# Attention pipeline: the slot schedule of the value products, output evacuation, fold and residual add across TensorE, ScalarE and VectorE

A Trainium2 kernel in raw Bass, reviewed for correctness before it was run.

## The reference

~~~python
import numpy as np
import jax
import jax.numpy as jnp
def _softmax(x, axis=-1):
    return jax.nn.softmax(x, axis=axis)
def _gelu(x):
    return jax.nn.gelu(x, approximate=True)
def _silu(x):
    return jax.nn.silu(x)
def _sigmoid(x):
    return jax.nn.sigmoid(x)
def _layernorm(x, axis=-1, eps=1e-05):
    m = jnp.mean(x, axis=axis, keepdims=True)
    v = jnp.var(x, axis=axis, keepdims=True)
    return (x - m) / jnp.sqrt(v + eps)
def _scatter_add(tgt, idx, src, axis=0):
    return tgt.at[idx].add(src)
def _segment_sum(src, seg, n):
    return jax.ops.segment_sum(src, seg, n)
kernel_name = 'mk_audio_tower_d1_tok_audfeat256_r4_a49ae5'
def setup_inputs(seed: int=0):
    np.random.seed(seed)
    _w = jnp.asarray
    def _rec_inputs():
        import jax
        import jax.numpy as jnp
        _rk = jax.random.key(seed)
        x = jax.random.uniform(jax.random.fold_in(_rk, 1), (32, 4, 250), jnp.float32, 0.0, 0.999986)
        return x
    x = _rec_inputs()
    def _L0_tok_setup():
        import jax, jax.numpy as jnp
        import numpy as np
        T = 8
        key = jax.random.key(seed)
        ks = jax.random.split(key, 9)
        bs, dims, L, d = (16, 4, 512, 64)
        x = jax.random.uniform(ks[0], (bs, dims, L), dtype=jnp.float32)
        s_in = 1.0 / np.sqrt(dims)
        s_d = 1.0 / np.sqrt(d)
        W1 = jax.random.uniform(ks[1], (d, dims), minval=-s_in, maxval=s_in, dtype=jnp.float32)
        b1 = jax.random.uniform(ks[2], (d,), minval=-s_in, maxval=s_in, dtype=jnp.float32)
        W2 = jax.random.uniform(ks[3], (d, d), minval=-s_d, maxval=s_d, dtype=jnp.float32)
        b2 = jax.random.uniform(ks[4], (d,), minval=-s_d, maxval=s_d, dtype=jnp.float32)
        W3 = jax.random.uniform(ks[5], (d, dims), minval=-s_in, maxval=s_in, dtype=jnp.float32)
        b3 = jax.random.uniform(ks[6], (d,), minval=-s_in, maxval=s_in, dtype=jnp.float32)
        W4 = jax.random.uniform(ks[7], (d, d), minval=-s_d, maxval=s_d, dtype=jnp.float32)
        b4 = jax.random.uniform(ks[8], (d,), minval=-s_d, maxval=s_d, dtype=jnp.float32)
        return dict(x=x, W1=W1, b1=b1, W2=W2, b2=b2, W3=W3, b3=b3, W4=W4, b4=b4)
    _L0_tok_all = _L0_tok_setup()
    _L0_tok_in = {k: v for k, v in _L0_tok_all.items() if k in ('W1', 'b1', 'W2', 'b2', 'W3', 'b3', 'W4', 'b4')}
    del _L0_tok_all
    def _L0_attn_setup():
        import jax, jax.numpy as jnp
        import numpy as np
        EPS = 1e-05
        def _ln(x, scale):
            mu = jnp.mean(x, axis=-1, keepdims=True)
            var = jnp.var(x, axis=-1, keepdims=True)
            return (x - mu) / jnp.sqrt(var + EPS) * scale
        key = jax.random.key(seed)
        k = jax.random.split(key, 8)
        B, S, E, H = (4, 512, 64, 8)
        n_layer = 12
        x = jax.random.normal(k[0], (B, S, E), dtype=jnp.float32)
        e = jax.random.normal(k[1], (B, S, E), dtype=jnp.float32)
        p = jax.random.normal(k[2], (S, E), dtype=jnp.float32)
        W_q = 0.02 * jax.random.normal(k[3], (H, E, E), dtype=jnp.float32)
        W_k = 0.02 * jax.random.normal(k[4], (H, E, E), dtype=jnp.float32)
        W_v = 0.02 * jax.random.normal(k[5], (H, E, E), dtype=jnp.float32)
        W_o = 0.02 / np.sqrt(2 * n_layer) * jax.random.normal(k[6], (E, H * E), dtype=jnp.float32)
        gamma = jnp.ones((1, H, 1, 1), dtype=jnp.float32)
        ln_scale = jnp.ones((E,), dtype=jnp.float32)
        return {'x': x, 'e': e, 'p': p, 'ln_scale': ln_scale, 'W_q': W_q, 'W_k': W_k, 'W_v': W_v, 'W_o': W_o, 'gamma': gamma}
    _L0_attn_all = _L0_attn_setup()
    _L0_attn_in = {k: v for k, v in _L0_attn_all.items() if k in ('e', 'p', 'ln_scale', 'W_q', 'W_k', 'W_v', 'W_o', 'gamma')}
    del _L0_attn_all
    def _L0_ffn_setup():
        import jax, jax.numpy as jnp
        import numpy as np
        B, S, H, F, E, K = (8, 1024, 64, 128, 16, 2)
        EPS = 1e-05
        key = jax.random.key(seed)
        ks = jax.random.split(key, 9)
        sc = 0.02
        return {'x': jax.random.normal(ks[0], (B, S, H), dtype=jnp.float32), 'gate_w': jax.random.normal(ks[1], (H, E), dtype=jnp.float32) * sc, 'gate_b': jnp.zeros((E,), dtype=jnp.float32), 'w1': jax.random.normal(ks[2], (E, H, F), dtype=jnp.float32) * sc, 'b1': jnp.zeros((E, F), dtype=jnp.float32), 'w2': jax.random.normal(ks[3], (E, F, H), dtype=jnp.float32) * sc, 'b2': jnp.zeros((E, H), dtype=jnp.float32), 'gamma': jnp.ones((H,), dtype=jnp.float32), 'beta': jnp.zeros((H,), dtype=jnp.float32)}
    _L0_ffn_all = _L0_ffn_setup()
    _L0_ffn_in = {k: v for k, v in _L0_ffn_all.items() if k in ('gate_w', 'gate_b', 'w1', 'b1', 'w2', 'b2', 'gamma', 'beta')}
    del _L0_ffn_all
    return {'x': x, 'L0_tok_W1': _L0_tok_in['W1'], 'L0_tok_b1': _L0_tok_in['b1'], 'L0_tok_W2': _L0_tok_in['W2'], 'L0_tok_b2': _L0_tok_in['b2'], 'L0_tok_W3': _L0_tok_in['W3'], 'L0_tok_b3': _L0_tok_in['b3'], 'L0_tok_W4': _L0_tok_in['W4'], 'L0_tok_b4': _L0_tok_in['b4'], 'L0_attn_e': _L0_attn_in['e'], 'L0_attn_p': _L0_attn_in['p'], 'L0_attn_ln_scale': _L0_attn_in['ln_scale'], 'L0_attn_W_q': _L0_attn_in['W_q'], 'L0_attn_W_k': _L0_attn_in['W_k'], 'L0_attn_W_v': _L0_attn_in['W_v'], 'L0_attn_W_o': _L0_attn_in['W_o'], 'L0_attn_gamma': _L0_attn_in['gamma'], 'L0_ffn_gate_w': _L0_ffn_in['gate_w'], 'L0_ffn_gate_b': _L0_ffn_in['gate_b'], 'L0_ffn_w1': _L0_ffn_in['w1'], 'L0_ffn_b1': _L0_ffn_in['b1'], 'L0_ffn_w2': _L0_ffn_in['w2'], 'L0_ffn_b2': _L0_ffn_in['b2'], 'L0_ffn_gamma': _L0_ffn_in['gamma'], 'L0_ffn_beta': _L0_ffn_in['beta']}
def reference(x, L0_tok_W1, L0_tok_b1, L0_tok_W2, L0_tok_b2, L0_tok_W3, L0_tok_b3, L0_tok_W4, L0_tok_b4, L0_attn_e, L0_attn_p, L0_attn_ln_scale, L0_attn_W_q, L0_attn_W_k, L0_attn_W_v, L0_attn_W_o, L0_attn_gamma, L0_ffn_gate_w, L0_ffn_gate_b, L0_ffn_w1, L0_ffn_b1, L0_ffn_w2, L0_ffn_b2, L0_ffn_gamma, L0_ffn_beta):
    import jax
    import jax.numpy as jnp
    def _L0_tok_ref(x, W1, b1, W2, b2, W3, b3, W4, b4):
        import jax, jax.numpy as jnp
        import numpy as np
        T = 8
        a = jnp.einsum('bdl,od->blo', x, W1) + b1
        bs, L, d = a.shape
        zcol = jnp.zeros((bs, 1, d), a.dtype)
        shift_r = lambda v: jnp.concatenate([zcol, v[:, :-1]], axis=1)
        shift_l = lambda v: jnp.concatenate([v[:, 1:], zcol], axis=1)
        up = jnp.zeros_like(a)
        down = jnp.zeros_like(a)
        for _ in range(T):
            up = jax.nn.relu(a + shift_r(up) @ W2.T + b2)
            down = jax.nn.relu(a + shift_l(down) @ W2.T + b2)
        c = jnp.einsum('bdl,od->blo', x, W3) + b3
        miu = jax.nn.relu(c + (shift_r(up) @ W4.T + b4) + (shift_l(down) @ W4.T + b4))
        return miu
    def _L0_attn_ref(x, e, p, ln_scale, W_q, W_k, W_v, W_o, gamma):
        import jax, jax.numpy as jnp
        import numpy as np
        EPS = 1e-05
        def _ln(x, scale):
            mu = jnp.mean(x, axis=-1, keepdims=True)
            var = jnp.var(x, axis=-1, keepdims=True)
            return (x - mu) / jnp.sqrt(var + EPS) * scale
        B, S, E = x.shape
        H = W_q.shape[0]
        xn = _ln(x, ln_scale)
        Q = jnp.einsum('bse,hef->bhsf', xn, W_q)
        K = jnp.einsum('bse,hef->bhsf', xn, W_k)
        V = jnp.einsum('bse,hef->bhsf', xn, W_v)
        q2 = jnp.sum(Q * Q, axis=-1)[..., :, None]
        k2 = jnp.sum(K * K, axis=-1)[..., None, :]
        qk = jnp.einsum('bhsf,bhtf->bhst', Q, K)
        sqdist = jnp.maximum(q2 + k2 - 2.0 * qk, 0.0)
        scores = jnp.exp(-gamma * sqdist)
        out = jnp.einsum('bhst,bhtf->bhsf', scores, V)
        out = out.transpose(0, 2, 1, 3).reshape(B, S, H * E)
        return out @ W_o.T
    def _L0_ffn_ref(x, gate_w, gate_b, w1, b1, w2, b2, gamma, beta):
        import jax, jax.numpy as jnp
        import numpy as np
        B, S, H, F, E, K = (8, 1024, 64, 128, 16, 2)
        EPS = 1e-05
        gate_logits = x @ gate_w + gate_b
        topk_vals, topk_idx = jax.lax.top_k(gate_logits, K)
        topk_w = jax.nn.softmax(topk_vals, axis=-1)
        h = jax.nn.relu(jnp.einsum('bsh,ehf->bsef', x, w1) + b1)
        expert_out = jnp.einsum('bsef,efh->bseh', h, w2) + b2
        sel = jnp.take_along_axis(expert_out, topk_idx[:, :, :, None], axis=2)
        moe = jnp.sum(topk_w[..., None] * sel, axis=2)
        y = x + moe
        mu = jnp.mean(y, axis=-1, keepdims=True)
        var = jnp.var(y, axis=-1, keepdims=True)
        return (y - mu) / jnp.sqrt(var + EPS) * gamma + beta
    h = _L0_tok_ref(x, L0_tok_W1, L0_tok_b1, L0_tok_W2, L0_tok_b2, L0_tok_W3, L0_tok_b3, L0_tok_W4, L0_tok_b4)
    h = h + _L0_attn_ref(_layernorm(h, axis=-1), L0_attn_e, L0_attn_p, L0_attn_ln_scale, L0_attn_W_q, L0_attn_W_k, L0_attn_W_v, L0_attn_W_o, L0_attn_gamma)
    h = h + _L0_ffn_ref(_layernorm(h, axis=-1), L0_ffn_gate_w, L0_ffn_gate_b, L0_ffn_w1, L0_ffn_b1, L0_ffn_w2, L0_ffn_b2, L0_ffn_gamma, L0_ffn_beta)
    return h
_drawn_inputs = setup_inputs
def setup_inputs(seed=0):
    import zlib
    import numpy as np
    out = dict(_drawn_inputs(seed))
    spreads = {'L0_attn_ln_scale': (1.0, 0.2),
     'L0_attn_gamma': (1.0, 0.2),
     'L0_ffn_gate_b': (0.0, 0.1),
     'L0_ffn_b1': (0.0, 0.8),
     'L0_ffn_b2': (0.0, 0.1),
     'L0_ffn_gamma': (1.0, 0.2),
     'L0_ffn_beta': (0.0, 0.1)}
    factors = {'L0_ffn_w1': 5.306, 'L0_ffn_w2': 3.525}
    for name, (base, spread) in spreads.items():
        noise = np.random.default_rng([zlib.crc32(name.encode()), seed]).standard_normal(out[name].shape)
        drawn = base * np.exp(spread * noise) if base else spread * noise
        out[name] = jnp.asarray(drawn.astype(out[name].dtype))
    for name, factor in factors.items():
        out[name] = (out[name] * factor).astype(out[name].dtype)
    return out
~~~

## The kernel before

This version passed the check below.

Parts that the change does not touch are left out, as marked.

~~~python
from contextlib import ExitStack
import numpy as np
import concourse.bass as bass
from concourse import mybir
ALU = mybir.AluOpType
ACT = mybir.ActivationFunctionType
AX = mybir.AxisListType
F32 = mybir.dt.float32
F32R = mybir.dt.float32r
BF16 = mybir.dt.bfloat16
ds = bass.ds
B, D_IN, L = 32, 4, 250
D = 64
H = 8
E = 16
F = 128
G = 16
R = 128 // E
STEPS = 8
T = L // 2
PAIRS = B // 2
C = 2 * L
CH = 4
NCHUNK = PAIRS * CH
LANES = 4
ROUNDS = 2
LP = PAIRS // (ROUNDS * LANES)
EPS = 1e-5
BIG = 3.0e38
PARTS = 3
XROWS = PARTS * PARTS * D_IN
AROWS = XROWS + PARTS
HALF = 64
XK = HALF + AROWS
ONES2 = 1.0019378662109375
Q_ROW, ONE_ROW, K_ROW, S_ROWS = 64, 80, 96, 112
C_IDENT = 0
C_W1, C_W2, C_MS1, C_MS2 = 128, 129, 130, 131
C_IND = 132
C_II = C_IND + H
C_COLS = C_II + D
def constants():
# ... lines 43 to 53 left out
    c[:, C_II:C_II + D] = np.tile(np.eye(D), (2, 1))
# ... lines 55 to 58 left out
def build(nc, cst, xin, xparts, aw1, aw2, cw1, cw2, w24, wqT, wkT, wvT, woT, wq, wk, gam, lns,
          gw, gb, w1, b1, w2, b2, fg, fb, out):
    with ExitStack() as ctx:
        def sb(name, shape, dt=F32):
            return ctx.enter_context(nc.sbuf_tensor(name, shape, dt))
        def sem(name):
            return ctx.enter_context(nc.semaphore(name))
        def f32(ap):
            return ap.bitcast(F32)
        bank = [ctx.enter_context(nc.psum_tensor(f"bank{i}", [128, 512], F32)) for i in range(8)]
# ... lines 69 to 107 left out
        def phase(*tensors):
            with ExitStack() as scope:
                return [[scope.enter_context(nc.sbuf_tensor(f"{name}{j}", shape, dt)) for j in range(n)]
# ... lines 111 to 139 left out
        b_ln, b_inv, b_hc, b_z, b_xn, b_sum = (sem(n) for n in ("b_ln", "b_inv", "b_hc", "b_z", "b_xn", "b_sum"))
        b_xt, b_rnd, b_s1 = sem("b_xt"), sem("b_rnd"), sem("b_s1")
        b_pj, b_ev, b_red, b_gl = (sem(n) for n in ("b_pj", "b_ev", "b_red", "b_gl"))
        b_dup = [sem(f"b_dup{u}") for u in range(4)]
# ... lines 144 to 159 left out
        W_LOADS = [(wqv_sb[0:64, :, :], wqT), (wko_sb[0:64, :, :], wkT),
                   (wqv_sb[64:128, :, :], wvT), (wko_sb[64:128, :, :], woT)]
        A_LOADS = [(c_sb, cst), (aw1_sb, aw1), (aw2_sb, aw2), (cw1_sb, cw1), (cw2_sb, cw2),
                   (w24_sb, w24), (gam_sb, gam)]
        B_LOADS = [(wraw[:, 0, :], wq), (wraw[:, 1, :], wk), (lns_sb, lns), (gw_sb, gw), (gb_sb, gb),
# ... lines 165 to 196 left out
        def _(sp):
# ... lines 198 to 215 left out
            def duplicate(p, j, u):
                sp.wait_ge(b_ev, 16 * p + 9 + 2 * u)
                for a in range(2):
                    sp.dma_start(f32(m1[j][64 - 64 * a:128 - 64 * a, 2 * u + a, :]),
                                 f32(m1[j][64 * a:64 * a + 64, 2 * u + a, :])).then_inc(b_dup[u], 16)
            def step_b(p, j, old2, old, new, ln):
                if new:
                    duplicate(p, j, 0)
                    duplicate(p, j, 1)
# ... lines 225 to 238 left out
        def _(gp):
# ... lines 240 to 295 left out
            def b_scales(p):
# ... lines 297 to 318 left out
                gp.tensor_tensor(xn[:, :, :, :], z[:, :, :].unsqueeze(2).to_broadcast([T, CH, 2, D]),
                                 lns4, ALU.mult).then_inc(b_xn, 1)
            def step_b(p, j, old2, old, new, ln):
                if first_step(p):
                    b_scales(0)
                if new:
                    for k in range(8):
                        q = k % 2
# ... lines 327 to 390 left out
        def _(act):
            for dst, src in A_LOADS:
                act.dma_start(full(dst), full(src)).then_inc(ld_a, 16)
            act.wait_ge(a_table, 1)
            act.activation(spare2[:, :], spare[:, :], ACT.Relu)
            act.wait_ge(a_xin, 16)
            for dst, src in W_LOADS:
                act.dma_start(full(dst), full(src)).then_inc(ld_w, 16)
            def evac(j, i, k):
                act.wait_ge(a_mm[j], i * STEPS + k + 1)
                ps = bank[2 * j][:, 0:C].rearrange("p (b l) -> p b l", b=2)
                if k < STEPS - 1:
                    act.activation(st_a[j][:, :, 1:L + 1], ps, ACT.Relu).then_inc(a_sa[j], 1)
                else:
                    wait(act, a_c[j], i)
                    act.activation(sh0[j][0:64, :, 1:L], ps[0:64, :, 0:L - 1], ACT.Relu)
                    act.activation(sh1[j][64:128, :, 0:L - 1], ps[64:128, :, L - 2::-1], ACT.Relu)\
                        .then_inc(a_sa[j], 1)
            def body_a(i):
                for k in range(STEPS):
                    for j in range(LANES):
                        evac(j, i, k)
                for j in range(0, LANES, 2):
                    act.wait_ge(a_c[j], i + 1)
                    wait(act, a_t[j], i)
                    act.activation(miu[j][:, :], bank[2 * j][:, 0:C], ACT.Relu).then_inc(a_miu[j], 1)
                for j in range(1, LANES, 2):
                    act.wait_ge(a_t[j], i + 1)
                    act.activation(tokens_a(j, i), lane_out(j), ACT.Copy).then_inc(a_h[j], 1)
            def round_b(p, j):
                act.wait_ge(b_xt, p + 1)
                wait(act, b_s1, p)
                act.activation(rnd1[:, :], bank[0][:, 0:C], ACT.Copy).then_inc(b_rnd, 1)
                if first_step(p):
                    act.wait_ge(s_prepg, PREP_G)
                wait(act, b_sc, 16 * (p - 1))
                act.activation(s2[j][0:64, :], bank[0][0:64, 0:C], ACT.Copy).then_inc(b_rnd, 1)
            act.wait_ge(s_prepg, PREP_GA)
            for i in range(ROUNDS):
                body_a(i)
            round_b(0, 0)
            def evac_y(p, b):
                act.wait_ge(b_pv, 8 * p + 4 * b + 4)
                wait(act, b_f, p)
                act.activation(y_att[b][:, :], bank[1][:, 0:L], ACT.Copy).then_inc(b_y, 1)
            def step_b(p, j, old2, old, new, ln):
                def exps(v, c):
                    n = 2 * v + c
                    n += 16 * (p - 1)
                    act.wait_ge(b_sc, n + 1)
                    wait(act, b_pv, 8 * (p - 1) + v - 3)
                    act.activation(prob[v % PROBS][:, :, c, :], bank[5 + n % 3][0:T, 0:C].rearrange("p (h l) -> p h l", h=2),
                                   ACT.Exp).then_inc(b_exp, 1)
                def unit(k):
                    src = bank[2 + k % 3]
                    act.wait_ge(b_pj, 16 * p + k + 1)
                    if is_g(k):
                        wait(act, b_sc, 16 * (p - 1))
                        for a in range(2):
                            last = act.activation(m1[j][64 * a:64 * a + 64, k - 8 + a, :],
                                                  src[64 * a:64 * a + 64, 0:C], ACT.Copy)
                        last.then_inc(b_ev, 1)
                    elif k < 8:
                        wait(act, b_sum, 8 * p + k - 1)
                        act.activation(sq[k % 2][:, :, :], src[0:T, :].rearrange("p (h d) -> p h d", h=H), ACT.Square)\
                            .then_inc(b_ev, 1)
                    else:
                        wait(act, b_pv, 8 * (p - 1))
                        act.activation(u_sb[j][:, (k - 8) // 2, :], src[0:T, :], ACT.Copy).then_inc(b_ev, 1)
                for v in range(8):
                    if new and v == 0 and not first_step(p):
                        round_b(p, j)
                    rest = list(units(v)) if new else []
                    for c in range(2):
                        if old:
                            exps(v, c)
                        if rest:
                            unit(rest.pop(0))
                    if v == 0 and old2:
                        evac_y(p - 2, 1)
                    if v == 4 and old:
                        evac_y(p - 1, 0)
                    for k in rest:
                        unit(k)
                    if new and v == 5:
                        act.wait_ge(b_qt, p + 1)
                        wait(act, b_s2, p)
                        act.activation(rnd2[64:S_ROWS, :], bank[0][64:S_ROWS, 0:C], ACT.Copy).then_inc(b_rnd2, 1)
                    if p == PAIRS:
                        start_c(v)
            def start_c(v):
                if v == 0:
                    normed(0)
                    tokens_c(0)
                else:
                    slot_c(0, v - 1)
            def step_b_tail(p, j, old2, old, new, ln):
                if p == PAIRS + 1:
                    evac_y(p - 2, 1)
                else:
                    step_b(p, j, old2, old, new, ln)
            def tokens_c(q):
                act.wait_ge(c_xt, q + 1)
                act.activation(cs1[q % 3][:, :], bank[2][:, 0:C], ACT.Copy).then_inc(c_s1, 1)
            def normed(q):
                act.wait_ge(c_inv, 3 * q + 3)
                wait(act, c_xt, q)
                wait(act, c_half, q - 3)
                for c in range(CH):
                    last = act.activation(cxn[q % 4][:, c, :, :], h_all[:, q * CH + c, :].unsqueeze(1).to_broadcast([T, 2, D]),
                                          ACT.Identity, bias=cnb[:, 0, c:c + 1], scale=cinv[:, 0, c:c + 1])
                last.then_inc(c_hn, 1)
            def result(q):
                act.wait_ge(c_inv, 3 * (q + 4) + 3)
                wait(act, c_gres, 2 * q - 1)
                for c in range(CH):
                    last = act.activation(yz[:, 0, c, :], yt[:, c, :], ACT.Identity, bias=cnb[:, 1, c:c + 1],
                                          scale=cinv[:, 1, c:c + 1])
                last.then_inc(c_yz, 1)
            def slot_c(p, v):
                q = p - 1
                if v == 3 and valid(p - 2):
                    act.wait_ge(c_dn, 8 * (p - 2) + 8)
                    wait(act, c_y, p - 2)
                    act.activation(y_low[:, :], bank[0][:, 0:C], ACT.Copy).then_inc(c_yl, 1)
                    act.activation(y_high[:, :], bank[1][:, 0:C], ACT.Copy).then_inc(c_yh, 1)
                if v == 4 and valid(p):
                    act.wait_ge(c_gate, gate_count(p, GATE_D))
                    if p == 0:
                        act.activation(top[:, 7, :], top[:, 6, :], ACT.Exp).then_inc(c_e, 1)
                    else:
                        act.activation(top[:, 9, :], top[:, 6, :], ACT.Sigmoid, scale=-1.0)
                        act.activation(top[:, 10, :], top[:, 6, :], ACT.Sigmoid).then_inc(c_e, 1)
                for g in (2 * v, 2 * v + 1):
                    if valid(q) and g in ACT_GROUPS:
                        n = len(ACT_GROUPS) * q + ACT_GROUPS.index(g)
                        act.wait_ge(c_up, 8 * q + v + 1)
                        wait(act, c_gatep, n - 2)
                        act.activation(relu_sb[n % 3][:, :], up_bank(g)[:, 0:C], ACT.Relu, bias=b1_sb[:, g:g + 1])\
                            .then_inc(c_relu, 1)
                if v == 1 and valid(p + 1):
                    normed(p + 1)
                if v == 5 and valid(p - 3):
                    result(p - 3)
                if v == 3 and valid(p + 1):
                    tokens_c(p + 1)
                if v == 6 and valid(p):
                    act.wait_ge(c_wt, p + 1)
                    wait(act, c_gated, (G - len(ACT_GROUPS)) * (p - 1))
                    wait(act, c_gatep, len(ACT_GROUPS) * (p - 1))
                    act.activation(wb[p % 2][:, :], bank[3][:, 0:C], ACT.Copy).then_inc(c_wbs, 1)
            steps(step_b_tail)
            slot_c(0, 7)
            for p in range(1, PAIRS + 3):
                for v in range(8):
                    slot_c(p, v)
        @block.vector
        def _(dve):
# ... lines 549 to 596 left out
                        evac(j, i, k)
                    if i == 1 and k == 4:
                        dve.wait_ge(a_h[0], 1)
                        norm(0, b_ln)
                for j in range(1, LANES, 2):
                    dve.wait_ge(a_c[j], i + 1)
                    wait(dve, a_t[j], i)
                    dve.tensor_scalar(miu[j][:, :], bank[2 * j][:, 0:C], 0.0, None, ALU.max).then_inc(a_miu[j], 1)
                for j in range(0, LANES, 2):
                    dve.wait_ge(a_t[j], i + 1)
                    dve.tensor_copy(tokens_a(j, i), lane_out(j)).then_inc(a_h[j], 1)
            def norm(p, s_ln):
                norm_stats(p, s_ln)
                norm_aggr(p, s_ln)
            def norm_stats(p, s_ln):
                for c in range(CH):
                    last = dve.bn_stats(stats[:, c, :], h_all[:, ds(p * CH + c, 1), :])
                last.then_inc(s_ln, 1)
            def norm_aggr(p, s_ln):
                dve.wait_ge(s_ln, 2 * p + 1)
                wait(dve, b_xn if s_ln is b_ln else c_hn, p)
                dve.memset(spare[:, :], 0.0)
                for c in range(CH):
                    last = dve.bn_aggr(aggr[:, c, :], stats[:, c, :])
                last.then_inc(s_ln, 1)
            def stack_b(p, j):
                dve.wait_ge(b_rnd, 2 * p + 2)
                wait(dve, b_sc, 16 * (p - 1))
                dve.scalar_tensor_tensor(s1[j][:, :], f32(rnd1[:, :]), c_sb[:, C_MS1:C_MS1 + 1],
                                         bank[0][:, 0:C], ALU.mult, ALU.add).then_inc(b_s1, 1)
            weights()
            dve.wait_ge(s_prepg, PREP_GA)
            for i in range(ROUNDS):
                body_a(i)
            stack_b(0, 0)
            for j in range(LANES):
                dve.wait_ge(a_h[j], ROUNDS)
            def residual(p, k):
                rows = h_all[:, ds(p * CH, CH), :]
                part = bank[0][0:T, :].rearrange("p (c a d) -> p c a d", c=CH, a=2)[:, :, k, :]
                if k == 0:
                    dve.wait_ge(b_f, p + 1)
                    dve.tensor_tensor(z2[:, :, :], part, rows, ALU.add).then_inc(b_half, 1)
                else:
                    dve.wait_ge(b_half, p + 1)
                    dve.tensor_tensor(rows, part, z2[:, :, :], ALU.add).then_inc(b_res, 1)
            def step_b(p, j, old2, old, new, ln):
                def caps(v, hh):
                    h = (2 * v + hh) % H
                    dve.wait_ge(b_exp, 16 * (p - 1) + 2 * v + 2)
                    part = prob[v % PROBS][:, hh, :, :]
                    dve.tensor_scalar(part, part, cap_hi[0:T, h:h + 1], cap_lo[0:T, h:h + 1], ALU.min, ALU.max)\
                        .then_inc(b_cap, 1)
                def unit(k):
                    if 2 <= k < 10:
                        n = k - 2
                        if n == 0:
                            wait(dve, b_qkw, 2 * p)
                        dve.wait_ge(b_sum, 8 * p + n + 1)
                        dve.tensor_reduce(qk[:, n // 2, n % 2, :], sq2[n % 2][:, :, :], AX.X, ALU.add)\
                            .then_inc(b_red, 1)
                    if is_g(k):
                        dve.wait_ge(b_ev, 16 * p + k + 1)
                        for a in range(2):
                            rows, h = slice(64 * a, 64 * a + 64), k - 8 + a
                            last = dve.tensor_tensor(m2[j][0:64, h, :], bank[2 + k % 3][rows, 0:C],
                                                     f32(m1[j][rows, h, :]), ALU.subtract)
                        last.then_inc(b_gl, 1)
                if p == PAIRS - 1:
                    wait(dve, b_xn, PAIRS)
                    c_stats(0)
                    c_aggr(0)
                for v in range(8):
                    if new and v == 0 and not first_step(p):
                        stack_b(p, j)
                    rest = list(units(v)) if new else []
                    for c in range(2):
                        if old2 and v == 3 and c == 0:
                            residual(p - 2, 1)
                        if rest:
                            unit(rest.pop(0))
                        if old:
                            caps(v, c)
                    for k in rest:
                        unit(k)
                    if v == 2 and old2:
                        residual(p - 2, 0)
                    if new and v == 5:
                        dve.wait_ge(b_rnd2, p + 1)
                        dve.scalar_tensor_tensor(s2[j][64:S_ROWS, :], f32(rnd2[64:S_ROWS, :]),
                                                 c_sb[64:S_ROWS, C_MS2:C_MS2 + 1], bank[0][64:S_ROWS, 0:C],
                                                 ALU.mult, ALU.add).then_inc(b_s2, 1)
                    if ln and v == 0:
                        norm_stats(p + 1, b_ln)
                    if ln and v == 1:
                        norm_aggr(p + 1, b_ln)
                    if p == PAIRS:
                        start_c(v)
            def start_c(v):
                if 0 < v < 7:
                    for g in (2 * v - 2, 2 * v - 1):
                        group_c(0, g)
            def c_stats(q):
                for c in range(CH):
                    last = dve.bn_stats(stats[:, c, :], h_all[:, q * CH + c, :])
                last.then_inc(c_ln, 1)
            def c_aggr(q):
                dve.wait_ge(c_ln, 2 * q + 1)
                wait(dve, c_inv, 3 * q)
                for c in range(CH):
                    last = dve.bn_aggr(cagg[:, 0, c, :], stats[:, c, :])
                last.then_inc(c_ln, 1)
            def step_b_tail(p, j, old2, old, new, ln):
                if p == PAIRS + 1:
                    pass
                else:
                    step_b(p, j, old2, old, new, ln)
            def gate_step(p, n):
                def done(ins):
                    ins.then_inc(c_gate, 1)
                def wide(t):
                    return t.unsqueeze(2).to_broadcast([T, CH, E])
                dsc = desc[:, :].unsqueeze(1).to_broadcast([T, CH, E])
                if n == 0:
                    dve.wait_ge(c_lg, p + 1)
                else:
                    dve.wait_ge(c_gate, gate_count(p, n - 1 if n == GATE_D else n))
                if n == 0:
                    parts = bank[3][0:T, 0:CH * E].rearrange("p (c e) -> p c e", c=CH)
                    done(dve.tensor_tensor(lg[:, 0, :, :], parts, gb_sb[:, :].unsqueeze(1).to_broadcast([T, CH, E]),
                                           ALU.add))
                k, src = (0, lg[:, 0, :, :]) if n < 7 else (1, lg[:, 3, :, :])
                if n in (1, 7):
                    done(dve.tensor_reduce(top[:, 2 * k, :], src, AX.X, ALU.max))
                if n in (2, 9):
                    done(dve.tensor_tensor(lg[:, 1, :, :], src, wide(top[:, 2 * k, :]), ALU.is_equal))
                if n in (3, 10):
                    done(dve.tensor_tensor(lg[:, 5, :, :], lg[:, 1, :, :], dsc, ALU.mult))
                if n in (4, 11):
                    done(dve.tensor_reduce(top[:, 2 * k + 1, :], lg[:, 5, :, :], AX.X, ALU.max))
                if n in (5, 12):
                    done(dve.tensor_tensor(lg[:, 2 + 2 * k, :, :], lg[:, 5, :, :], wide(top[:, 2 * k + 1, :]),
                                           ALU.is_equal))
                if n == 6:
                    done(dve.scalar_tensor_tensor(lg[:, 3, :, :], lg[:, 2, :, :], -BIG, lg[:, 0, :, :],
                                                  ALU.mult, ALU.add))
                if n == 8:
                    done(dve.tensor_tensor(top[:, 6, :], top[:, 2, :], top[:, 0, :], ALU.subtract))
                if n == (13 if p == 0 else 16):
                    dve.wait_ge(c_e, p + 1)
                if n == 13:
                    done(dve.tensor_scalar(top[:, 8, :], top[:, 7, :], 1.0, None, ALU.add))
                if n == 14:
                    done(dve.reciprocal(top[:, 9, :], top[:, 8, :]))
                if n == 15:
                    done(dve.tensor_tensor(top[:, 10, :], top[:, 9, :], top[:, 7, :], ALU.mult))
                if n == 16:
                    dve.tensor_tensor(lg[:, 5, :, :], lg[:, 2, :, :], wide(top[:, 9, :]), ALU.mult)
                    done(dve.tensor_tensor(lg[:, 6, :, :], lg[:, 4, :, :], wide(top[:, 10, :]), ALU.mult))
                if n == 17:
                    wait(dve, c_wt, p)
                    first, second = (lg[:, k, :, :].unsqueeze(3).to_broadcast([T, CH, E, R]) for k in (5, 6))
                    done(dve.tensor_tensor(wtok[:, :, :, :], first, second, ALU.add))
# ... lines 760 to 787 left out
            GATE_AT = {2: (0,), 3: (1, 2, 3), 4: (4, 5, 6), 5: (7, 8, 9), 6: (10, 11), 7: (12, 16), 8: (17,)}
# ... lines 789 to 815 left out
        def _(pe):
# ... lines 817 to 886 left out
                    last = pe.transpose(bank[0][:, c * T:(c + 1) * T],
                                        xn[:, c, :, :].rearrange("p a d -> p (a d)"), ident[0:T, 0:T])
                last.then_inc(b_xt, 1)
            for i in range(ROUNDS):
                body_a(i)
            def products(p, v, jj, hh):
                b = v // 4
                pe.wait_ge(b_cap, 16 * p + 2 * v + hh + 1)
                if hh == 0:
                    if v == 0:
                        pe.wait_ge(b_ev, 16 * (p + 1))
                    if v % 4 == 0:
                        wait(pe, b_y, 2 * p + b)
                h = (2 * v + hh) % H
                for c in range(2):
                    last = pe.matmul(bank[1][64 * c:64 * c + 64, 0:L], u_sb[jj][:, 2 * b + c, h * D:(h + 1) * D],
                                     prob[v % PROBS][:, hh, c, :], start=h == 0, stop=h == H - 1)
                if hh == 1:
                    last.then_inc(b_pv, 1)
            def fold_b(p):
                pe.wait_ge(b_y, 2 * p + 2)
                for c in range(CH):
                    last = pe.transpose(bank[0][0:T, c * 128:(c + 1) * 128],
                                        y_att[c // 2][:, (c % 2) * T:(c % 2 + 1) * T], ident)
                last.then_inc(b_f, 1)
            def step_b(p, j, old2, old, new, ln):
                o = 1 - j
                def scores(v, c):
                    b, hp, n = v // 4, v % 4, 16 * (p - 1) + 2 * v + c
                    wait(pe, b_exp, n - 2)
                    if v < 4 and c == 0:
                        pe.wait_ge(b_gl, 4 * (p - 1) + hp + 1)
                        pe.wait_ge(b_dup[hp], 32 * p)
                    cols = slice((2 * b + c) * T, (2 * b + c + 1) * T)
                    ps = bank[5 + n % 3][0:T, 0:C].rearrange("p (h l) -> p h l", h=2)
                    pe.matmul(ps, s1[o][:, cols], m1[o][:, 2 * hp:2 * hp + 2, b * L:(b + 1) * L],
                              start=True, stop=False)
                    pe.matmul(ps, s2[o][:, cols], m2[o][:, 2 * hp:2 * hp + 2, b * L:(b + 1) * L],
                              start=False, stop=True).then_inc(b_sc, 1)
                def unit(k):
                    dst = bank[2 + k % 3]
                    if k < 3:
                        wait(pe, b_ev, 16 * p)
                        wait(pe, b_gl, 4 * p)
                        if first_step(p) and k == 0:
                            for n in range(LANES):
                                pe.wait_ge(a_h[n], ROUNDS)
                    elif is_g(k - 3):
                        pe.wait_ge(b_gl, 4 * p + (k - 11) // 2 + 1)
                    else:
                        pe.wait_ge(b_ev, 16 * p + k - 2)
                    if k == 0:
                        pe.wait_ge(b_s1, p + 1)
                    c, q = (k // 2, k % 2) if k < 8 else ((k - 8) // 2, 2)
                    for hi_lo, first in ((0, True), (1, False)):
                        if not is_g(k):
                            w = (wqku_hi, wqku_lo)[hi_lo]
                            last = pe.matmul(dst[0:T, :], s1[j][:, c * T:(c + 1) * T], w[:, q, :],
                                             start=first, stop=not first)
                        else:
                            w = (wg_hi, wg_lo)[hi_lo]
                            last = pe.matmul(dst[:, 0:C], w[:, (k - 8) * 64:(k - 6) * 64],
                                             s1[j][:, :], start=first, stop=not first)
                    last.then_inc(b_pj, 1)
                for v in range(8):
                    if new and v == 0 and not first_step(p):
                        tokens_b(p)
                    if old and v == 0:
                        pe.wait_ge(b_row, 32 * p)
                    rest = list(units(v)) if new else []
                    for c in range(2):
                        if old:
                            scores(v, c)
                        if rest:
                            unit(rest.pop(0))
                    for k in rest:
                        unit(k)
                    for n in (v - 2, v - 1) if v % 2 == 0 else ():
                        for hh in range(2):
                            if v == 0 and old2:
                                products(p - 2, n + 8, j, hh)
                            if v > 0 and old:
                                products(p - 1, n, o, hh)
                    if old2 and v == 1:
                        if new:
                            pe.wait_ge(b_s1, p + 1)
                        fold_b(p - 2)
                    if new and v == 5:
                        pe.wait_ge(b_qkw, 2 * p + 2)
                        wait(pe, b_res, p - 1)
                        for c in range(CH):
                            last = pe.transpose(bank[0][0:S_ROWS, c * T:(c + 1) * T], qkw[:, c, :], ident[0:T, 0:T])
                        last.then_inc(b_qt, 1)
                    if p == PAIRS:
                        start_c(v)
            def start_c(v):
                if v == 0:
                    pe.wait_ge(b_ev, 16 * PAIRS)
                    tokens_c(0)
                else:
                    slot_c(0, v - 1)
            def step_b_tail(p, j, old2, old, new, ln):
                if p == PAIRS + 1:
                    for n in (6, 7):
                        for hh in range(2):
                            products(p - 2, n, j, hh)
                else:
                    step_b(p, j, old2, old, new, ln)
            LO, HI = slice(0, 64), slice(64, 128)
            def up(q, v):
                if v == 0:
                    pe.wait_ge(c_s1, q + 1)
                for g in (2 * v, 2 * v + 1):
                    wait_read(pe, *((q, g - 4) if g >= 4 else (q - 1, g + 12)))
                for cols in (LO, HI):
                    for g, rows in ((2 * v, LO), (2 * v + 1, HI)):
                        last = pe.matmul(up_bank(g)[cols, 0:C], w1_sb[rows, g, cols], cs1[q % 3][rows, :],
                                         start=True, stop=True)
                last.then_inc(c_up, 1)
            def extra(q):
                pe.wait_ge(c_wbs, q + 1)
                for cols, part in ((LO, slice(0, L)), (HI, slice(L, C))):
                    for rows, y in ((LO, bank[0]), (HI, bank[1])):
                        pe.matmul(y[cols, part], b2f[rows, :], wb[q % 2][rows, part], start=False, stop=False,
                                  skip_group_check=True)
            def down(q, v):
                if v == 0 and q == 0:
                    pe.wait_ge(b_res, PAIRS)
                for g in (2 * v, 2 * v + 1):
                    wait_gated(pe, q, g)
                for rows, y, copied in ((LO, bank[0], c_yl), (HI, bank[1], c_yh)):
                    if v == 0:
                        wait(pe, copied, q)
                    for g, cols in ((2 * v, LO), (2 * v + 1, HI)):
                        last = pe.matmul(y[cols, 0:C], w2_sb[rows, g, :], gated[g % 8][rows, :],
                                         start=v == 0, stop=v == 7, skip_group_check=True)
                last.then_inc(c_dn, 1)
            def logits(p):
                pe.wait_ge(c_s1, p + 1)
                wait(pe, c_wbs, p)
                for c in range(CH):
                    for lo, hi in ((0, 64), (64, T)):
                        last = pe.matmul(bank[3][lo:hi, c * E:(c + 1) * E], cs1[p % 3][LO, c * T + lo:c * T + hi],
                                         gw_sb[:, :], start=True, stop=True)
                last.then_inc(c_lg, 1)
            def tokens_c(q):
                pe.wait_ge(c_hn, q + 1)
                wait(pe, c_yt, q - 3)
                for c in range(CH):
                    last = pe.transpose(bank[2][:, c * T:(c + 1) * T],
                                        cxn[q % 4][:, c, :, :].rearrange("p a d -> p (a d)"), ident[0:T, 0:T])
                last.then_inc(c_xt, 1)
            def weights_c(p):
                pe.wait_ge(c_gate, gate_count(p, GATE))
                wait(pe, c_wbs, p)
                for c in range(CH):
                    last = pe.transpose(bank[3][:, c * T:(c + 1) * T],
                                        wtok[:, c, :, :].rearrange("p e r -> p (e r)"), ident[0:T, 0:T])
                last.then_inc(c_wt, 1)
            def fold_c(q):
                pe.wait_ge(c_y, q + 1)
                pe.wait_ge(c_s1, min(q + 4, PAIRS))
                for c in range(CH):
                    last = pe.transpose(bank[2][0:T, c * 128:(c + 1) * 128], y_moe[:, c * T:(c + 1) * T], ident)
                last.then_inc(c_f, 1)
            def slot_c(p, v):
                if valid(p - 1):
                    up(p - 1, v)
                if p == 1 and v == 1:
                    fold_b(PAIRS - 1)
                if v == 0 and valid(p):
                    logits(p)
# ... lines 1059 to 1078 left out
SPLIT = 4
PREP_A = 5
PREP_W = 8
PREP_GX = 4
PREP_GA = PREP_GX + 6 * LANES
PREP_G = PREP_GA + 36
GATE_D = 9
PROBS = 4
ACT_GROUPS = (1, 4, 6, 9, 12, 14)
GATE = 18
def kernel(**inputs):
# ... lines 1090 to 1095 left out
    def stacked(w, bias, halves):
        o = np.zeros((XK, D), np.float32)
        for r in range(halves):
            if w is not None:
                o[r * HALF:r * HALF + XROWS] = np.tile(np.repeat(w.T, PARTS, axis=0), (PARTS, 1))
# ... lines 1101 to 1108 left out
    arrays = {
# ... lines 1110 to 1115 left out
        "w24": np.stack([np.tile(W2T, (2, 1)), np.tile(W4T, (2, 1))], axis=1),
# ... lines 1117 to 1120 left out
        "wq": np.tile(w_q.transpose(1, 0, 2).reshape(D, H * D), (2, 1)),
        "wk": np.tile(w_k.transpose(1, 0, 2).reshape(D, H * D), (2, 1)),
# ... lines 1123 to 1126 left out
        "w1": np.tile(w1.transpose(1, 2, 0, 3).reshape(D, G, 128), (2, 1, 1)),
# ... lines 1128 to 1135 left out
    for name, v in arrays.items():
        v = np.ascontiguousarray(v)
        ins[f"in_{name}"] = v
        args[name] = nc.dram_tensor(f"in_{name}", v.shape, mybir.dt.from_np(v.dtype), kind="ExternalInput").ap()
    out = nc.dram_tensor("out", (B, L, D), F32, kind="ExternalOutput").ap()
    xparts = nc.dram_tensor("xparts", (2, PARTS, D_IN * B * L), BF16, kind="Internal").ap()
# ... lines 1142 to 1145 left out
~~~

## The change

The change moves the tail of the attention pipeline later within each eight-slot step, so that engines wait less on results that have only just been requested. Value products run in odd slots, one slot further behind their scores. The evacuations of `bank[1]`, the fold transposes and the two residual adds each move two slots later. The explicit `b_s1` wait in front of the fold is dropped, because the first projection unit of the same step has already made TensorE wait for that count.

~~~diff
--- before.py
+++ after.py
@@ -465,11 +465,11 @@
                         if old:
                             exps(v, c)
                         if rest:
                             unit(rest.pop(0))
-                    if v == 0 and old2:
+                    if v == 2 and old2:
                         evac_y(p - 2, 1)
-                    if v == 4 and old:
+                    if v == 6 and old:
                         evac_y(p - 1, 0)
                     for k in rest:
                         unit(k)
                     if new and v == 5:
@@ -670,17 +670,17 @@
                     if new and v == 0 and not first_step(p):
                         stack_b(p, j)
                     rest = list(units(v)) if new else []
                     for c in range(2):
-                        if old2 and v == 3 and c == 0:
+                        if old2 and v == 5 and c == 0:
                             residual(p - 2, 1)
                         if rest:
                             unit(rest.pop(0))
                         if old:
                             caps(v, c)
                     for k in rest:
                         unit(k)
-                    if v == 2 and old2:
+                    if v == 4 and old2:
                         residual(p - 2, 0)
                     if new and v == 5:
                         dve.wait_ge(b_rnd2, p + 1)
                         dve.scalar_tensor_tensor(s2[j][64:S_ROWS, :], f32(rnd2[64:S_ROWS, :]),
@@ -960,18 +960,16 @@
                         if rest:
                             unit(rest.pop(0))
                     for k in rest:
                         unit(k)
-                    for n in (v - 2, v - 1) if v % 2 == 0 else ():
+                    if old2 and v == 3:
+                        fold_b(p - 2)
+                    for n in (v - 3, v - 2) if v % 2 else ():
                         for hh in range(2):
-                            if v == 0 and old2:
+                            if v == 1 and old2:
                                 products(p - 2, n + 8, j, hh)
-                            if v > 0 and old:
+                            if v > 1 and old:
                                 products(p - 1, n, o, hh)
-                    if old2 and v == 1:
-                        if new:
-                            pe.wait_ge(b_s1, p + 1)
-                        fold_b(p - 2)
                     if new and v == 5:
                         pe.wait_ge(b_qkw, 2 * p + 2)
                         wait(pe, b_res, p - 1)
                         for c in range(CH):
~~~

## The check

The check is the build for the chip, then a run in the instruction-level simulator with its race detector on. The run must end, and the outputs must be finite and agree with the reference within bounds. The ways it can end:

A. it passes
B. a data race: two accesses to the same memory (SBUF, PSUM or DRAM) that nothing orders, a PSUM bank conflict among them
C. a semaphore race: a wait that different increments can meet, or an increment or clear that is not ordered with a wait and can change what the wait sees
D. deadlock or hang: instructions wait on each other for ever, whether the build finds the cycle, the simulator stops, or the run times out
E. NaN or inf turns up in an output or on the way
F. wrong values: finite, but they differ from the reference by more than the check allows
G. a read of memory that was never written or still holds another tile's data, or an access out of bounds
H. the build refuses the kernel: no space, an operand or instruction that the hardware rules do not allow, or a check of the builder such as low-precision accumulation
I. the chip stops the program with an error

## The review, before the run

**Trip mapping.** `for n in (v - 3, v - 2) if v % 2 else ()` gives these products in step p:
- v=1: n=-2,-1, which become products 6,7 of p-2 through `n + 8`.
- v=3: 0,1 of p-1. v=5: 2,3. v=7: 4,5.

All eight run once, in order. Step 1 has `old2` false, so v=1 does nothing. The tail step still issues 6,7 of pair 15.

**prob ring (4 slots).** `exps(v, c)` waits `b_pv >= 8*(p-1)+v-3`.
- v=0,1 need products 4,5 of p-2, issued at v=7 of the previous step.
- v=2,3 need products 6,7, issued at v=1.
- v=4,5 need products 0,1, issued at v=3.
- v=6,7 need products 2,3, issued at v=5.

TensorE must not need those exps before it issues the products. `scores` waits `b_exp >= n-2`, so score (3,1) needs exp (2,0), (5,1) needs (4,0), and (7,1) needs (6,0). Each depends on a product from an earlier TensorE slot, so there is no cycle.

**bank[1] and y_att.**
- Product 0 of p-1 (v=3) waits `b_y >= 2(p-1)`. That is `evac_y(p-2,1)` on ScalarE at v=2, which needs products 6,7 from v=1.
- Product 4 (v=7) waits for `evac_y(p-1,0)` at v=6, which needs product 3 from v=5.
- `y_att[0]` is rewritten only after `wait(act, b_f, p)`, which covers the fold at v=3.

**bank[0].** The order is tokens (v=0), fold (v=3), residual reads (VectorE v=4 and v=5), then the query/key transpose (TensorE v=5).
- The dropped wait is covered by `if k == 0: pe.wait_ge(b_s1, p + 1)` in `unit(0)`. The unit-9 reduction must finish for the v=5 transpose, so unit 0 should come no later than v=3, and units precede the fold within a slot. `stack_b` waits `b_rnd >= 2p+2`, so the ScalarE reads are covered too.
- The transpose at v=5 waits `b_res >= p-1`. The matching `residual(p-2, 1)` comes first in VectorE's v=5, before its `b_rnd2` wait. It needs caps 4, hence exps 4 and product 0, all earlier. This is tight but not circular.
- In step 16 there is no new pair. Fold 15 follows residual 14 because that residual precedes caps 5 to 7 in VectorE order, and products 5 to 7 wait for those caps. The old code relied on the same chain.

The PSUM page of the Trainium skill forbids two engines in one bank and quadrant at once. The waits above keep them apart.

**u_sb.** Its writer waits `b_pv >= 8*(p-1)`, now met at TensorE v=1. Units 9 and up should come after that under any plausible split of 16 units.

**Start of phase C, inside step 16.** VectorE's slot-4 gate work probably waits for `c_e` from ScalarE at v=5. That needs score (5,1) and product 1, which depend only on caps 0 and 1. ScalarE's v=6 evacuation needs caps 3. No loop closes.

**Numerics, shapes, semaphore counts.** Operands, `start`/`stop` flags and increments per step are unchanged. Each affected semaphore keeps one incrementing engine.

**Least trusted place.** ScalarE's `normed(0)` and `tokens_c(0)` in step 16, v=0, used to follow `evac_y(14,1)`, and therefore all products of pair 14. They no longer do. `phase()` releases its allocations at once, so SBUF is shared between phases. If `cxn` or `cs1` overlay `u_sb[0]`, products 14/6 and 14/7 would race with those writes. Likewise VectorE's gate tensors at v=2 and v=3 no longer follow the fold. The allocation list is not shown. The large `m1[0]` and `m2[0]`, dead by step 16, are a likelier overlay.

Chances: A 79%, B 10%, C 1%, D 6%, E 1%, F 1%, G 1%, H 1%, I 0%.
Forecast: A

## The result

The version passed the check.

## An earlier try

An earlier version of this change failed with a data race:

~~~text
PsumBankConflict: PSUM bank conflict (core 0): Activation READ(bank1) and the earlier PE WRITE(bank1) both use PSUM bank 1, partitions 0-31, and nothing orders them: the earlier instruction is PE instruction #687 and engine Activation is only synchronized with PE instructions through #680. Two engines may not access one 2048-byte PSUM bank within the same 32-partition quadrant at the same time, reads included and whether or not their bytes overlap (here partitions 0-63 on PE and 0-127 on Activation): the bank is one single-ported RAM per partition and the hardware does not arbitrate. On trn2 the NEFF runs to completion and NRT reports TRAINIUM_NC_ERROR_TYPE_PSUM_COLLISION (NRT_EXEC_COMPLETED_WITH_ERR, code 1004), a colliding read can return corrupted data and a colliding Activation or DVE write is mostly dropped; measured for every pairing of a PE write, an Activation read or write and a DVE read or write in one block, clean across quadrants and across banks. Order the two with a semaphore wait, or put them on different banks. (neuron-cc's scheduler fences such pairs, in a pass concourse does not run; Tile serializes the accesses to each PSUM bank.)
[cut]
~~~

From that version to this one:

~~~diff
--- before.py
+++ after.py
@@ -426,26 +426,26 @@
                 wait(act, b_sc, 16 * (p - 1))
                 act.activation(s2[j][0:64, :], bank[0][0:64, 0:C], ACT.Copy).then_inc(b_rnd, 1)
             act.wait_ge(s_prepg, PREP_GA)
             for i in range(ROUNDS):
                 body_a(i)
             round_b(0, 0)
             def evac_y(p, b):
                 act.wait_ge(b_pv, 8 * p + 4 * b + 4)
                 wait(act, b_f, p)
-                act.activation(y_att[b][:, :], bank[1][:, Y_COLS * b:Y_COLS * b + L], ACT.Copy).then_inc(b_y, 1)
+                act.activation(y_att[b][:, :], bank[1][:, 0:L], ACT.Copy).then_inc(b_y, 1)
             def step_b(p, j, old2, old, new, ln):
                 def exps(v, c):
                     n = 2 * v + c
                     n += 16 * (p - 1)
                     act.wait_ge(b_sc, n + 1)
-                    wait(act, b_pv, 8 * (p - 1) + v - PROBS + 1)
-                    act.activation(prob[(8 * (p - 1) + v) % PROBS][:, :, c, :], bank[5 + n % 3][0:T, 0:C].rearrange("p (h l) -> p h l", h=2),
+                    wait(act, b_pv, 8 * (p - 1) + v - 3)
+                    act.activation(prob[v % PROBS][:, :, c, :], bank[5 + n % 3][0:T, 0:C].rearrange("p (h l) -> p h l", h=2),
                                    ACT.Exp).then_inc(b_exp, 1)
                 def unit(k):
                     src = bank[2 + k % 3]
                     act.wait_ge(b_pj, 16 * p + k + 1)
                     if is_g(k):
                         wait(act, b_sc, 16 * (p - 1))
                         for a in range(2):
                             last = act.activation(m1[j][64 * a:64 * a + 64, k - 8 + a, :],
                                                   src[64 * a:64 * a + 64, 0:C], ACT.Copy)
@@ -460,19 +460,19 @@
                 for v in range(8):
                     if new and v == 0 and not first_step(p):
                         round_b(p, j)
                     rest = list(units(v)) if new else []
                     for c in range(2):
                         if old:
                             exps(v, c)
                         if rest:
                             unit(rest.pop(0))
-                    if v == 3 and old2:
+                    if v == 2 and old2:
                         evac_y(p - 2, 1)
                     if v == 6 and old:
                         evac_y(p - 1, 0)
                     for k in rest:
                         unit(k)
                     if new and v == 5:
                         act.wait_ge(b_qt, p + 1)
                         wait(act, b_s2, p)
                         act.activation(rnd2[64:S_ROWS, :], bank[0][64:S_ROWS, 0:C], ACT.Copy).then_inc(b_rnd2, 1)
@@ -638,19 +638,19 @@
                     dve.wait_ge(b_f, p + 1)
                     dve.tensor_tensor(z2[:, :, :], part, rows, ALU.add).then_inc(b_half, 1)
                 else:
                     dve.wait_ge(b_half, p + 1)
                     dve.tensor_tensor(rows, part, z2[:, :, :], ALU.add).then_inc(b_res, 1)
             def step_b(p, j, old2, old, new, ln):
                 def caps(v, hh):
                     h = (2 * v + hh) % H
                     dve.wait_ge(b_exp, 16 * (p - 1) + 2 * v + 2)
-                    part = prob[(8 * (p - 1) + v) % PROBS][:, hh, :, :]
+                    part = prob[v % PROBS][:, hh, :, :]
                     dve.tensor_scalar(part, part, cap_hi[0:T, h:h + 1], cap_lo[0:T, h:h + 1], ALU.min, ALU.max)\
                         .then_inc(b_cap, 1)
                 def unit(k):
                     if 2 <= k < 10:
                         n = k - 2
                         if n == 0:
                             wait(dve, b_qkw, 2 * p)
                         dve.wait_ge(b_sum, 8 * p + n + 1)
                         dve.tensor_reduce(qk[:, n // 2, n % 2, :], sq2[n % 2][:, :, :], AX.X, ALU.add)\
@@ -883,35 +883,30 @@
             def tokens_b(p):
                 pe.wait_ge(b_xn, p + 1)
                 wait(pe, b_s2, p)
                 for c in range(CH):
                     last = pe.transpose(bank[0][:, c * T:(c + 1) * T],
                                         xn[:, c, :, :].rearrange("p a d -> p (a d)"), ident[0:T, 0:T])
                 last.then_inc(b_xt, 1)
             for i in range(ROUNDS):
                 body_a(i)
-            def batch(n0):
-                for n in range(max(n0, 0), min(n0 + BATCH, 8 * PAIRS)):
-                    for hh in range(2):
-                        products(n // 8, n % 8, n // 8 % 2, hh)
             def products(p, v, jj, hh):
                 b = v // 4
                 pe.wait_ge(b_cap, 16 * p + 2 * v + hh + 1)
                 if hh == 0:
                     if v == 0:
                         pe.wait_ge(b_ev, 16 * (p + 1))
                     if v % 4 == 0:
-                        wait(pe, b_y, 2 * p + b - 1)
+                        wait(pe, b_y, 2 * p + b)
                 h = (2 * v + hh) % H
                 for c in range(2):
-                    last = pe.matmul(bank[1][64 * c:64 * c + 64, Y_COLS * b:Y_COLS * b + L],
-                                     u_sb[jj][:, 2 * b + c, h * D:(h + 1) * D],
-                                     prob[(8 * p + v) % PROBS][:, hh, c, :], start=h == 0, stop=h == H - 1)
+                    last = pe.matmul(bank[1][64 * c:64 * c + 64, 0:L], u_sb[jj][:, 2 * b + c, h * D:(h + 1) * D],
+                                     prob[v % PROBS][:, hh, c, :], start=h == 0, stop=h == H - 1)
                 if hh == 1:
                     last.then_inc(b_pv, 1)
             def fold_b(p):
                 pe.wait_ge(b_y, 2 * p + 2)
                 for c in range(CH):
                     last = pe.transpose(bank[0][0:T, c * 128:(c + 1) * 128],
                                         y_att[c // 2][:, (c % 2) * T:(c % 2 + 1) * T], ident)
                 last.then_inc(b_f, 1)
             def step_b(p, j, old2, old, new, ln):
@@ -960,40 +955,45 @@
                         pe.wait_ge(b_row, 32 * p)
                     rest = list(units(v)) if new else []
                     for c in range(2):
                         if old:
                             scores(v, c)
                         if rest:
                             unit(rest.pop(0))
                     for k in rest:
                         unit(k)
-                    n = 8 * (p - 1) + v
-                    if old and n % BATCH == 0:
-                        batch(n - BATCH)
                     if old2 and v == 3:
                         fold_b(p - 2)
+                    for n in (v - 3, v - 2) if v % 2 else ():
+                        for hh in range(2):
+                            if v == 1 and old2:
+                                products(p - 2, n + 8, j, hh)
+                            if v > 1 and old:
+                                products(p - 1, n, o, hh)
                     if new and v == 5:
                         pe.wait_ge(b_qkw, 2 * p + 2)
                         wait(pe, b_res, p - 1)
                         for c in range(CH):
                             last = pe.transpose(bank[0][0:S_ROWS, c * T:(c + 1) * T], qkw[:, c, :], ident[0:T, 0:T])
                         last.then_inc(b_qt, 1)
                     if p == PAIRS:
                         start_c(v)
             def start_c(v):
                 if v == 0:
                     pe.wait_ge(b_ev, 16 * PAIRS)
                     tokens_c(0)
                 else:
                     slot_c(0, v - 1)
             def step_b_tail(p, j, old2, old, new, ln):
                 if p == PAIRS + 1:
-                    batch((8 * PAIRS - 1) // BATCH * BATCH)
+                    for n in (6, 7):
+                        for hh in range(2):
+                            products(p - 2, n, j, hh)
                 else:
                     step_b(p, j, old2, old, new, ln)
             LO, HI = slice(0, 64), slice(64, 128)
             def up(q, v):
                 if v == 0:
                     pe.wait_ge(c_s1, q + 1)
                 for g in (2 * v, 2 * v + 1):
                     wait_read(pe, *((q, g - 4) if g >= 4 else (q - 1, g + 12)))
                 for cols in (LO, HI):
@@ -1075,21 +1075,19 @@
                 for v in range(8):
                     slot_c(p, v)
 SPLIT = 4
 PREP_A = 5
 PREP_W = 8
 PREP_GX = 4
 PREP_GA = PREP_GX + 6 * LANES
 PREP_G = PREP_GA + 36
 GATE_D = 9
-PROBS = 6
-BATCH = 3
-Y_COLS = 256
+PROBS = 4
 ACT_GROUPS = (1, 4, 6, 9, 12, 14)
 GATE = 18
 def kernel(**inputs):
     import concourse.bacc as bacc
     from concourse.bass_utils import run_bass_kernel_spmd
     def a(name):
         return np.asarray(inputs[name])
     def rows(x, n):
         return np.broadcast_to(x[None], (n,) + x.shape)
~~~

## Which parts matter

Each of these was run through the same check:

- the change without its part at lines 469 to 471 (from `if v == 0 and old2:`) of the kernel before: deadlocked ("DeadlockException: Deadlock detected! / simulate(): machine quiescent with 19 timeline(s) still parked — deadlock: /   core 0 I-11193: parked on DeviceAcquire { device: Engine { engine: PE, component: WAIT_STAGE }, role: OTHER, parts: DeviceParts { mask: 65535, mode: 0 } }")
- the change without its part at lines 674 to 674 (from `if old2 and v == 3 and c == 0:`) of the kernel before: deadlocked ("DeadlockException: Deadlock detected! / simulate(): machine quiescent with 53 timeline(s) still parked — deadlock: /   core 0 I-113: parked on SemWait { wait: SyncWait { sync_type: semaphore, id: 162, ant_name: Some("b_s2"), wait_mode: sem_ge_imm, wait_value: Some(3), wait_reg: None }, receive_overhead_ns: 0 }")
- the change without its part at lines 964 to 973 (from `for n in (v - 2, v - 1) if v % 2 == 0 else ():`) of the kernel before: deadlocked ("DeadlockException: Deadlock detected! / simulate(): machine quiescent with 25 timeline(s) still parked — deadlock: /   core 0 I-107: parked on SemWait { wait: SyncWait { sync_type: semaphore, id: 152, ant_name: Some("b_ev"), wait_mode: sem_ge_imm, wait_value: Some(41), wait_reg: None }, receive_overhead_ns: 0 }")

## Why

**`bank[1]`: one accumulator, two engines.** TensorE writes it in `products` and ScalarE reads it in `evac_y`. Two waits make them alternate.
- The read waits `b_pv, 8 * p + 4 * b + 4`, the last product of its half.
- The first product of a half waits `b_y, 2 * p + b`, every earlier evacuation.

The earlier try split the bank at columns 0 and 256 and relaxed the second wait to `2 * p + b - 1`. Half 1 could then be written while half 0 was read. The tool named such a pair, without saying which half each side used: Activation READ(bank1) against an earlier PE WRITE(bank1), "whether or not their bytes overlap". The passing version uses one column range and the full count.

**The moves depend on each other.** The three runs with a part left out show this.

*Products and fold left in their old slots.* In step 2, TensorE reaches `fold_b(0)` at v=1 and waits `b_y >= 2`. The second evacuation, `evac_y(0, 1)`, is at ScalarE v=2, behind `exps(2, 0)`. That exp needs `scores(2, 0)`, which TensorE issues at v=2, after the fold. The circle closes. The parked wait `b_ev` 41 equals `16 * 2 + 9`, the value `duplicate` awaits for pair 2, so it agrees with a stop in step 2. In the passing version the fold is at TensorE v=3, behind `scores(2, 0)`.

*Second residual left at v=3.* In step 2, VectorE waits `b_half >= 1` at v=3. The first increment in the printed lines, from `residual(0, 0)`, is at v=4 on the same engine, so VectorE waits on its own later instruction. The parked `b_s2` 3 fits: the third `b_s2` increment is VectorE's at v=5 of step 2.

*Evacuations left at v=0 and v=4.* Step 16 holds a cycle that the printed lines close.
- ScalarE at v=0 waits in `evac_y(14, 1)` for `b_pv >= 120`.
- Products 6 and 7 of pair 14 are at TensorE v=1, behind `tokens_c(0)` at v=0, which waits `c_hn >= 1`.
- That increment comes from `normed(0)`, which stands after the evacuation in ScalarE's v=0.

In the passing version `normed(0)` and `tokens_c(0)` come before the evacuation, so TensorE gets to v=1. The tool excerpt names only an instruction parked on TensorE's wait stage. Whether that run stopped here, or in an earlier step through the left-out `units` split, is not settled.

**`bank[0]`.** Its users in a step are the token transpose with its reads in `round_b` and `stack_b`, the fold (TensorE v=3), two residual reads (VectorE v=4 and v=5) and the query/key transpose (TensorE v=5) with its reads on ScalarE and VectorE.
- The fold has no `b_s1` wait of its own. `unit(0)` holds `pe.wait_ge(b_s1, p + 1)` on the same queue, and `stack_b` itself waits `b_rnd, 2 * p + 2`, so the ScalarE reads are included.
- The first residual read waits `b_f, p + 1`, and the second waits `b_half, p + 1`, which the first raises.
- The last transpose waits `b_res, p - 1`, met by `residual(p - 2, 1)`, VectorE's first work at v=5.

Removing the separate `b_s1` wait was not run alone. The slot of unit 0 is left out, but the race detector accepted the order.

**`prob`.** `exps` waits `8 * (p - 1) + v - 3`, exactly the product that last read slot `v % 4`. At v=4 this is product 0, at TensorE v=3. That product waits for the evacuation at ScalarE v=2, which is earlier in ScalarE order.

**Not settled.** The change with the first residual left at v=2 was not run. SBUF placement across phases is left out, and the run shows only that this build has no race there.

## On a chip

The PSUM page of the Trainium skill says the hardware does not arbitrate a shared bank and quadrant, so a chip run rests on the same `b_pv` and `b_y` waits. `b_pv` is raised only by the last of the four column-tiled matmuls of a product; the TensorE page of the Trainium skill supports this, since matmuls complete in program order. No chip run and no timing is shown, so whether the later slots save time is open.

## The review in hindsight

The forecast was right. The step that decided it was mapping products, evacuations and fold to slots on each engine and checking their waits against code order, with the `b_y` wait of `bank[1]` at its centre.

One flaw: the review saw that `normed(0)` and `tokens_c(0)` in step 16 "used to follow `evac_y(14,1)`" and treated the new order only as a possible SBUF race. It did not trace TensorE there. `pe.wait_ge(c_hn, q + 1)` in TensorE's `tokens_c` stands at v=0, ahead of products 6 and 7, so the new order is needed to avoid a deadlock. The run showed no race from the possible overlay it distrusted.

The review also did not say that the parts of the change must go in together. With any of three of them left out the kernel deadlocks.

## What to carry to other kernels

When work is moved to a later slot on one engine, list its waiters and feeders on every engine, its own included, and place each in code order. Leaving one part in its old slot while the rest moved ended in deadlock here three times, once through a wait inside a single engine's own queue. Check the last steps separately, where work of the next phase is inserted between the old instructions. Splitting a PSUM bank by columns does not let one engine write while another reads; the wait has to cover the bank and quadrant.
